# A change to a kernel

A Trainium2 kernel in raw Bass. Each change is traced through the code before it is run; then its result is given, and at the end why.

## The inputs

The reference program's inputs, by name, type and shape:

~~~text
x: float32 [4, 512, 256]
ctx_1024: float32 [4, 64, 256]
L0_attn_q_weight: float32 [256, 16, 16]
L0_attn_v_weight: float32 [256, 16, 16]
L0_attn_out_w: float32 [256, 256]
L0_attn_out_b: float32 [256]
L0_xattn_Wq: float32 [256, 1024]
L0_xattn_bq: float32 [1024]
L0_xattn_Wk: float32 [256, 1024]
L0_xattn_bk: float32 [1024]
L0_xattn_Wv: float32 [256, 1024]
L0_xattn_bv: float32 [1024]
L0_xattn_Wo: float32 [1024, 256]
L0_xattn_bo: float32 [256]
L0_ffn_Ws: float32 [256, 8]
L0_ffn_bs: float32 [8]
L0_ffn_W1: float32 [8, 256, 1024]
L0_ffn_b1: float32 [8, 1024]
L0_ffn_W2: float32 [8, 1024, 256]
L0_ffn_b2: float32 [8, 256]
~~~

## The kernel

This version passes the check below. Parts that the changes do not touch are left out, as marked.

~~~python
def build_program(nc, A, out):
    import concourse.bass as bass
    from concourse import mybir
    from concourse.alu_op_type import AluOpType as ALU
    from contextlib import ExitStack
    import numpy as np
    F32, F32R, BF16 = mybir.dt.float32, mybir.dt.float32r, mybir.dt.bfloat16
    I32, U32 = mybir.dt.int32, mybir.dt.uint32
    ACT = mybir.ActivationFunctionType
    AX = mybir.AxisListType
    P = 128
    T, B, D = A["x"].shape
    ROWS = T * B
    NT = ROWS // P
    NJ = B // P
    MC = D // P
    HS = A["L0_attn_q_weight"].shape[1]
    HD = D // HS
    CB, CK, _ = A["ctx_1024"].shape
    HX = 16
    DK = A["L0_xattn_Wq"].shape[1] // HX
    HK = HX * CK
    NC = HX * DK // P
    E = A["L0_ffn_Ws"].shape[1]
    CAP = ROWS // E
    F = A["L0_ffn_W1"].shape[2]
    FC = F // P
    NH = CAP // P
    PAIRS = [(0, 1), (0, 2), (0, 3), (2, 3), (1, 3), (1, 2)]
    NP = len(PAIRS)
    NBITS = 30
    SEARCHES = NBITS // 2
    LOW_BITS = 14
    HIGH_ROUNDS = (NBITS - LOW_BITS) // 2
    EPS = 1e-5
    NV = 5
# ... lines 37 to 39 left out
    xn3_dram = nc.dram_tensor("xn3_rows", (ROWS, D), F32, kind="Internal").ap()
    xn3_tiles = xn3_dram.rearrange("(i p) d -> p i d", p=P)
    ctx_rows = A["ctx_1024"].rearrange("b k d -> (b k) d").rearrange("(a p) d -> p a d", p=P)
    chunked = lambda w: w.rearrange("(c p) n -> p c n", p=P)
    wq_s = chunked(A["L0_attn_q_weight"].rearrange("m h d -> m (h d)"))
    wv_s = chunked(A["L0_attn_v_weight"].rearrange("m h d -> m (h d)"))
    ow_s = chunked(A["L0_attn_out_w"])
    class At:
        def __init__(self, i, o, size):
            self.i, self.o, self.size = i, o, size
            self.n = i * size + o
        def __add__(self, k):
            return At(self.i, self.o + k, self.size)
        def within(self, count):
            return not isinstance(self.n, int) or 0 <= self.n < count
        @property
        def slot(self):
            return self.o % 2
        @property
        def uses(self):
            return self.i * (self.size // 2) + self.o // 2
        @property
        def group(self):
            return self.i + self.o // self.size
    def wait(eng, sem, value):
        if isinstance(value, int) and value <= 0:
            return
        eng.wait_ge(sem, value)
    class Order:
        def __init__(self, eng, sem):
            self.eng, self.sem, self.base, self.k = eng, sem, 0, 0
        def __call__(self, ins):
            self.k += 1
            ins.then_inc(self.sem, 1)
            self.eng.wait_ge(self.sem, self.base + self.k)
        def enter(self, i, links):
            self.before, self.links = self.base + self.k, links
            self.base, self.k = self.before + i * links, 0
        def leave(self, rounds):
            assert self.k == self.links, f"{self.k} links in the loop's body"
            self.base, self.k = self.before + rounds * self.links, 0
    ctx = ExitStack()
    with ctx:
        sem = lambda name: ctx.enter_context(nc.semaphore(name))
        def region(tensors, stack=None):
            got = [(stack or ctx).enter_context(nc.sbuf_tensor(n, s, d)) for n, s, d in tensors]
            return got if len(got) > 1 else got[0]
        def overlay(*sets):
            def size(tensors):
                return sum(int(np.prod(s[1:])) * (2 if d == BF16 else 4) for _, s, d in tensors)
            order = sorted(range(len(sets)), key=lambda k: size(sets[k]))
            got = {}
            for k in order[:-1]:
                with ExitStack() as turn:
                    got[k] = [turn.enter_context(nc.sbuf_tensor(n, s, d)) for n, s, d in sets[k]]
            got[order[-1]] = [ctx.enter_context(nc.sbuf_tensor(n, s, d)) for n, s, d in sets[order[-1]]]
            return [got[k] for k in range(len(sets))]
        ident, mask16 = region([("ident", [P, P], F32), ("mask16", [P, P], F32)])
        blk_ones, blk_tri = region([("blk_ones", [P, P], BF16), ("blk_tri", [P, P], BF16)])
        one_col = region([("one_col", [P, 2], F32)])
        neg_half = region([("neg_half", [P, NT], F32)])
# ... lines 101 to 103 left out
        stats, mv, rstd = region([("stats", [P, NT, 6], F32), ("mv", [P, NT, 2], F32), ("rstd", [P, NT], F32)])
# ... lines 105 to 118 left out
        (X,), (onehot, iota_rep, xg) = overlay(
            [("X", [P, NT, D], F32)],
            [("onehot", [P, 2, P, NT], BF16), ("iota_rep", [P, P, NT], BF16), ("xg", [P, 2, NH, D], F32)])
# ... lines 122 to 124 left out
        (G_hi, G_lo), (W1_hi, W1_lo), (_, W1_raw) = overlay(
            [("G_hi", [P, MC, CB, HK], F32R), ("G_lo", [P, MC, CB, HK], F32R)],
            [("W1_hi", [P, MC, 4, F], F32R), ("W1_lo", [P, MC, 4, F], F32R)],
            [("beside1", [P, MC, 4, F], F32), ("W1_raw", [P, MC, 4, F], F32)])
        (H_hi, H_lo), attn, (W2_hi, W2_lo), (_, W2_raw) = overlay(
            [("H_hi", [P, CB, NC, D], F32R), ("H_lo", [P, CB, NC, D], F32R)],
            [("xn1", [P, T, D], F32), ("xnT", [P, MC, T, P], F32), ("q", [P, 2, T, D], F32),
             ("dif0", [P, NP, D], F32), ("sq", [P, NP, D], F32), ("acc", [P, T, D], F32),
             ("wqa", [P, MC, D], F32), ("wva", [P, MC, D], F32),
             ("owa", [P, MC, D], F32), ("owT", [P, MC, D], F32), ("Nw", [P, MC, D], F32),
             ("MTs", [P, MC, P], F32), ("dist", [P, NP, HS], F32),
             ("Wk", [P, MC, HK], F32), ("ctx_sb", [P, 2, D], F32), ("bias_raw", [3 * NC, P], F32),
             ("b1_raw", [E * FC, P], F32),
             ("outb_bc", [P, D], F32), ("Wq", [P, MC, HK], F32)],
            [("W2_hi", [P, 4, FC, D], F32R), ("W2_lo", [P, 4, FC, D], F32R)],
            [("beside2", [P, 4, FC, D], F32), ("W2_raw", [P, 4, FC, D], F32)])
        (xn1, xnT, q, dif0, sq, acc, wqa, wva, owa, owT, Nw, MTs, dist, Wk, ctx_sb,
         bias_raw, b1_raw, outb_bc, Wq) = attn
        dif = [dif0[:], Wq[:].rearrange("p a n -> p (a n)")[:, 0:NP * D].rearrange("p (a n) -> p a n", a=NP)]
        (WqT, mixT, _, ctxT, Wv, Wo), late, ffn = overlay(
            [("WqT", [P, NC, D], F32), ("mixT", [P, MC, T, P], F32), ("room", [P, 2 * D], F32),
             ("ctxT", [P, MC, CB * CK], F32), ("Wv", [P, MC, HK], F32),
# ... lines 147 to 161 left out
        bank = lambda i: ctx.enter_context(nc.psum_tensor(f"bank{i}", [P, 512], F32))
        banks = [bank(0), bank(1)]
        q_banks = ctx.enter_context(nc.psum_tensor("q_banks", [P, T, D], F32))
# ... lines 165 to 169 left out
        ld_x = [sem(f"ld_x{j}") for j in range(NJ)]
        ld = {n: sem(f"ld_{n}") for n in ("cols", "ctx", "wqa", "attw", "outb", "small", "wq", "wk", "wv")}
        xn3_stored = sem("xn3_stored")
        x2_stored = sem("x2_stored")
        ident_ready, mask_ready, consts_ready, ones_ready = (
            sem(n) for n in ("ident_ready", "mask_ready", "consts_ready", "ones_ready"))
        pool_order, dve_order = sem("pool_order"), sem("dve_order")
        full = [sem(f"full{b}") for b in range(8)]
        cols_ready, ctxT_ready, owT_ready, MT_ready, Nw_ready = (
            sem(n) for n in ("cols_ready", "ctxT_ready", "owT_ready", "MT_ready", "Nw_ready"))
        WqT_ready, bq_placed, kv_ready = (
            sem(n) for n in ("WqT_ready", "bq_placed", "kv_ready"))
# ... lines 182 to 184 left out
        var1_ready, rstd1_ready, xn1_ready, xnT_ready, q_ready = (
            sem(n) for n in ("var1_ready", "rstd1_ready", "xn1_ready", "xnT_ready", "q_ready"))
# ... lines 187 to 191 left out
        turns = [("ctxT", 4, ctxT_ready, 1), ("owT", 5, owT_ready, 1), ("MT", 6, MT_ready, 1)]
# ... lines 193 to 196 left out
        G_BANKS = (5, 5, 5, 2, 5, 2, 5, 2)
        def KV_turns(c):
            return [(f"KV{c}", 4, V_ready, c + 1)]
        def G_turns(c):
            return [(f"G{c}{m}", G_BANKS[c] + m, G_ready, MC * c + m + 1) for m in range(MC)]
        def block_turns(what, j):
            bank, by = {"T": (0, xnT_ready), "M": (0, mixT_ready), "q": (2, dif_ready), "y": (0, x1_ready)}[what]
            return [(f"{what}{j}{m}", bank + m, by, j + 1 if what == "q" else 2 * j + m + 1) for m in range(2)]
        turns += block_turns("T", 1) + [("WqT2", 5, WqT_ready, 3)] + block_turns("q", 1)
        turns += [("WqT3", 6, WqT_ready, 4)] + KV_turns(0)
        turns += block_turns("T", 2) + G_turns(0) + KV_turns(1) + block_turns("q", 2)
        turns += block_turns("M", 0) + G_turns(1) + block_turns("y", 0)
        turns += block_turns("T", 3) + KV_turns(2) + block_turns("q", 3)
        turns += block_turns("M", 1) + G_turns(2) + block_turns("y", 1)
        turns += KV_turns(3) + G_turns(3) + block_turns("M", 2) + KV_turns(4) + block_turns("y", 2)
# ... lines 212 to 214 left out
        H_BANKS = ((4, 7), (5, 0), (1, 4), (7, 5), (4, 5), (7, 4), (5, 7), (4, 5))
# ... lines 216 to 220 left out
        for what, b, by, count in turns:
# ... lines 222 to 227 left out
        def bank_free(what):
            b, _, before = where[what]
            if before:
                nc.tensor.wait_ge(*before)
            return banks[b]
        def bank_full(eng, what):
            b, n, _ = where[what]
            eng.wait_ge(full[b], n + 1)
            return banks[b]
        def filled(mm, what):
            mm.then_inc(full[where[what][0]], 1)
        block = ctx.enter_context(nc.Block())
        v3 = lambda ap, a: ap.rearrange("p (a n) -> p a n", a=a)
        raw = lambda ap: ap.bitcast(F32)
        by_chunk = lambda bank: v3(bank[:], MC * CB)
        def of_head(G, c, h):
            return G[:].rearrange("p m b n -> p (m b) n")[:, :, c * P + h * DK:c * P + (h + 1) * DK]
        def bias_load(eng, k, name):
            eng.dma_start(bias_raw[k * NC:(k + 1) * NC, :], A[name].rearrange("(c p) -> c p", p=P)).then_inc(ld["cols"], 16)
        def row_broadcast(ap, n):
            return ap.rearrange("(a n) -> a n", a=1).to_broadcast([P, n])
        def sp_part1(sp):
            def load_x(j):
                sp.dma_start(X[:, j::NJ, :], x_rows[:, j::NJ, :]).then_inc(ld_x[j], 16)
            load_x(0)
            sp.dma_start(wqa[:], wq_s).then_inc(ld["wqa"], 16)
            sp.dma_start(ctx_sb[:], ctx_rows).then_inc(ld["ctx"], 16)
            sp.dma_start(owa[:], ow_s).then_inc(ld["attw"], 16)
            sp.dma_start(wva[:], wv_s).then_inc(ld["attw"], 16)
            load_x(1)
            load_x(2)
            sp.dma_start(Wq[:], chunked(A["L0_xattn_Wq"])).then_inc(ld["wq"], 16)
            load_x(3)
            sp.dma_start(Wk[:], chunked(A["L0_xattn_Wk"])).then_inc(ld["wk"], 16)
            sp.dma_start(Wv[:], chunked(A["L0_xattn_Wv"])).then_inc(ld["wv"], 16)
            sp.dma_start(Wo[:], chunked(A["L0_xattn_Wo"])).then_inc(xn3_stored, 16)
        def pool_constants(pool, order):
            g = nc.gpsimd
            g.memset(neg_half[:], -0.5)
            g.memset(eps_col[:], EPS)
            g.memset(neg_one[:], -1.0)
            order(g.memset(ident[:], 0.0))
            g.affine_select(out=ident[:], in_=ident[:], compare_op=ALU.not_equal, fill=1.0, base=0,
                            pattern=[[-1, P]], channel_multiplier=1).then_inc(ident_ready, 1)
        def pool_tables(pool, order):
            g = nc.gpsimd
            order(g.memset(mask16[:], 1.0 / HD ** 0.5))
            m16 = mask16[:].rearrange("p (a n) -> p a n", n=HD)
            order(g.affine_select(out=m16, in_=m16, compare_op=ALU.is_ge, fill=0.0, base=0,
                                  pattern=[[-HD, P // HD], [0, HD]], channel_multiplier=1))
            g.affine_select(out=m16, in_=m16, compare_op=ALU.is_ge, fill=0.0, base=HD - 1,
                            pattern=[[HD, P // HD], [0, HD]], channel_multiplier=-1).then_inc(mask_ready, 1)
        def pool_more_tables(pool, order):
            g = nc.gpsimd
# ... lines 282 to 302 left out
            g.memset(turned[:, 4:5], -1.0)
            g.tensor_scalar(blk_half[:], blk_ones[:], 0.5, None, ALU.mult).then_inc(consts_ready, 1)
        def pool_part1(pool, order):
            g = nc.gpsimd
            def inverse_std(tiles, var_ready, n, done):
                pool.wait_ge(var_ready, n)
                order(g.tensor_scalar(rstd[:, tiles], mv[:, tiles, 1], EPS, None, ALU.add))
                k = len(range(*tiles.indices(NT)))
                order(g.tensor_tensor(rstd[:, tiles], rstd[:, tiles], neg_half[:, 0:k], ALU.pow))
                order(g.tensor_tensor(nmean[:, tiles], mv[:, tiles, 0], rstd[:, tiles], ALU.mult))
                g.tensor_scalar(nmean[:, tiles], nmean[:, tiles], -1.0, None, ALU.mult).then_inc(done, 1)
            inverse_std(slice(0, NT, NJ), var1_ready, 1, rstd1_ready)
            pool_tables(pool, order)
            inverse_std(slice(1, NT, NJ), var1_ready, 2, rstd1_ready)
            pool_more_tables(pool, order)
            for j in range(2, NJ):
                inverse_std(slice(j, NT, NJ), var1_ready, j + 1, rstd1_ready)
            pool.wait_ge(ld["outb"], 16)
            for s in range(NJ):
                if s >= 1:
                    pool.wait_ge(scaled, s)
                    g.tensor_tensor(acc[:], acc[:], q[:, (s - 1) % 2], ALU.add).then_inc(mixed, 1)
                pool.wait_ge(xn1_ready, T * (s + 1))
                g.tensor_tensor(X[:, s::NJ, :], X[:, s::NJ, :],
                                outb_bc[:].unsqueeze(1).to_broadcast([P, T, D]), ALU.add).then_inc(xb_ready, 1)
                pool.wait_ge(weighted, s + 1)
                if s >= 1:
                    pool.wait_ge(full[1], where[f"M{s - 1}1"][1] + 1)
                pair_sums(g, dif[s % 2], order).then_inc(summed, 1)
            pool.wait_ge(scaled, NJ)
            g.tensor_tensor(acc[:], acc[:], q[:, (NJ - 1) % 2], ALU.add).then_inc(mixed, 1)
            for j in range(NJ):
                inverse_std(slice(j, NT, NJ), var2_ready, j + 1, rstd2_ready)
        def pair_sums(eng, w, order):
            order(eng.tensor_tensor(acc[:, 0:4:3, :], w[:, 0:3:2, :], w[:, 1:4:2, :], ALU.add))
            order(eng.tensor_tensor(acc[:, 1:3, :], w[:, 5:6, :].to_broadcast([P, 2, D]), w[:, 4:0:-3, :], ALU.add))
            order(eng.tensor_tensor(acc[:, 0:4:3, :], acc[:, 0:4:3, :], w[:, 2:5:2, :], ALU.add))
            return eng.tensor_tensor(acc[:, 1:3, :], acc[:, 1:3, :], w[:, 0:4:3, :], ALU.subtract)
        def act_part1(act):
            a = nc.scalar
            def normalise(j):
                act.wait_ge(rstd1_ready, j + 1)
                if j >= 1:
                    act.wait_ge(full[1], where[f"T{j - 1}1"][1] + 1)
                for t in range(T):
                    i = t * NJ + j
                    a.activation(xn1[:, t], X[:, i], ACT.Identity, bias=nmean[:, i:i + 1],
                                 scale=rstd[:, i:i + 1]).then_inc(xn1_ready, 1)
            def xnT_evac(j):
                for m in range(MC):
                    ps = bank_full(act, f"T{j}{m}")
                    a.activation(xnT[:, m], v3(ps[:], T), ACT.Copy).then_inc(xnT_ready, 1)
            def q_evac(j, *halves):
                if j >= 2:
                    act.wait_ge(mixed, j - 1)
                for m in halves or range(2):
                    ps = bank_full(act, f"q{j}{m}")
                    a.activation(q[:, j % 2, 2 * m:2 * m + 2], v3(ps[:], 2), ACT.Copy).then_inc(q_ready, 1)
            def squares(j):
                act.wait_ge(dif_ready, j + 1)
                if j >= 1:
                    act.wait_ge(dist_ready, j)
                a.activation(sq[:], dif[j % 2], ACT.Square).then_inc(sq_ready, 1)
            def weights_of(j):
                act.wait_ge(dist_ready, j + 1)
                if j >= 1:
                    act.wait_ge(weighted, j)
                    act.wait_ge(scaled, j)
                a.activation(ex[:, NP], dist[:, 0], ACT.Exp, scale=-1.0 / HD ** 0.5)
                a.activation(ex[:, 0:NP], dist[:], ACT.Exp, scale=-1.0 / HD ** 0.5).then_inc(ex_ready, 1)
            def K_evac(c):
                ps = bank_full(act, f"KV{c}")
                if c >= 2:
                    b, n, _ = where[f"G{c - 2}1"]
                    act.wait_ge(full[b], n + 1)
                a.activation(kT[:, c % 2], ps[:, 0:CB * CK], ACT.Identity,
                             bias=bias_cols[:, NC + c:NC + c + 1]).then_inc(kv_ready, 1)
            def V_evac(c):
                ps = bank_full(act, f"KV{c}")
                a.activation(V_T[:, c], v3(ps[:, CB * CK:2 * CB * CK], CB), ACT.Identity,
                             bias=bias_cols[:, 2 * NC + c:2 * NC + c + 1]).then_inc(V_ready, 1)
            def KV_evac(c):
                K_evac(c)
                V_evac(c)
            def mixT_evac(j):
                for m in range(MC):
                    ps = bank_full(act, f"M{j}{m}")
                    a.activation(mixT[:, m], v3(ps[:], T), ACT.Copy).then_inc(mixT_ready, 1)
            def G_evac(c):
                for h in range(2):
                    ps = bank_full(act, f"G{c}{h}")
                    a.activation(of_head(G_hi, c, h), by_chunk(ps), ACT.Copy, scale=DK ** -0.5).then_inc(G_hi_ready, 1)
            act.wait_ge(ident_ready, 1)
            a.activation(warm[:], ident[:, 0:1], ACT.Exp)
            for k, name in enumerate(("L0_xattn_bq", "L0_xattn_bk", "L0_xattn_bv")):
                bias_load(act, k, name)
            act.dma_start(b1_raw[:], A["L0_ffn_b1"].rearrange("e (c p) -> (e c) p", p=P)).then_inc(ld["cols"], 16)
            act.dma_start(outb_bc[:], row_broadcast(A["L0_attn_out_b"], D)).then_inc(ld["outb"], 16)
            normalise(0)
            act.dma_start(bo_bc[:], row_broadcast(A["L0_xattn_bo"], D)).then_inc(ld["small"], 16)
            act.dma_start(bs_bc[:], row_broadcast(A["L0_ffn_bs"], E)).then_inc(ld["small"], 16)
            act.dma_start(ws_sb[:], chunked(A["L0_ffn_Ws"])).then_inc(ld["small"], 16)
            act.wait_ge(ld_x[0], 16)
            ps = bank_full(act, "ctxT")
            a.activation(ctxT[:], v3(ps[:], MC), ACT.Copy).then_inc(ctxT_ready, 1)
            ps = bank_full(act, "owT")
            a.activation(owT[:], v3(ps[:], MC), ACT.Copy).then_inc(owT_ready, 1)
            xnT_evac(0)
            normalise(1)
            q_evac(0)
            ps = bank_full(act, "cols")
            a.activation(bias_cols[:], ps[:, 0:3 * NC], ACT.Copy).then_inc(cols_ready, 1)
            a.activation(b1_cols[:], ps[:, 32:32 + E * FC], ACT.Copy).then_inc(cols_ready, 1)
            ps = bank_full(act, "N")
            a.activation(Nw[:], v3(ps[:], MC), ACT.Copy).then_inc(Nw_ready, 1)
            squares(0)
            xnT_evac(1)
            weights_of(0)
            q_evac(1)
            normalise(2)
            KV_evac(0)
            squares(1)
            xnT_evac(2)
            G_evac(0)
            weights_of(1)
            KV_evac(1)
            q_evac(2)
            mixT_evac(0)
            G_evac(1)
            normalise(3)
            squares(2)
            xnT_evac(3)
            weights_of(2)
            KV_evac(2)
            q_evac(3)
# ... lines 438 to 453 left out
        def dve_part1(dve, order):
            v = nc.vector
            def statistics(j, var_ready):
                for t in range(T):
                    ins = v.bn_stats(stats[:, t * NJ + j, :], X[:, t * NJ + j, :])
                order(ins)
                for t in range(T):
                    ins = v.bn_aggr(mv[:, t * NJ + j, :], stats[:, t * NJ + j, :])
                ins.then_inc(var_ready, 1)
            def low_parts(c):
                for h in range(2):
                    ps = bank_full(dve, f"G{c}{h}")
                    dve.wait_ge(G_hi_ready, 2 * c + h + 1)
                    v.scalar_tensor_tensor(out=of_head(G_lo, c, h), in0=by_chunk(ps), scalar=DK ** -0.5,
                                           in1=raw(of_head(G_hi, c, h)), op0=ALU.mult,
                                           op1=ALU.subtract).then_inc(G_ready, 1)
            def WqT_evac(k):
                ps = v3(bank_full(dve, f"WqT{k}")[:], 2)
                for c in range(2):
                    ins = v.tensor_scalar(WqT[:, 2 * k + c, 0:D - 1], ps[:, c, 0:D - 1], ps[:, c, D - 1:D], None,
                                          ALU.subtract)
                ins.then_inc(WqT_ready, 1)
            def add_residual(j):
                dve.wait_ge(xb_ready, j + 1)
                for m in range(2):
                    ps = bank_full(dve, f"y{j}{m}")
                    rows = X[:, 2 * m * NJ + j:(2 * m + 1) * NJ + j + 1:NJ, :]
                    v.tensor_tensor(rows, v3(ps[:], 2), rows, ALU.add).then_inc(x1_ready, 1)
            def statistics2(j):
                dve.wait_ge(x1_ready, 2 * (j + 1))
                statistics(j, var2_ready)
            def scale(j):
                dve.wait_ge(summed, j + 1)
                v.tensor_tensor(by_head(acc[:]), by_head(acc[:]),
                                rden.rearrange("p a h -> p (a h)").unsqueeze(2).to_broadcast([P, T * HS, HD]),
                                ALU.mult).then_inc(scaled, 1)
            by_head = lambda ap: ap.rearrange("p a (h d) -> p (a h) d", d=HD)
            def differences(s):
                Q, w = q[:, s % 2], dif[s % 2]
                dve.wait_ge(q_ready, 2 * (s + 1))
                if s == 1:
                    bank_full(dve, "WqT3")
                v.tensor_tensor(w[:, 0:3], q_banks[:, 1:4], Q[:, 0:1].to_broadcast([P, 3, D]), ALU.subtract)
                v.tensor_tensor(w[:, 3:5], q_banks[:, 3:4].to_broadcast([P, 2, D]), Q[:, 2:0:-1], ALU.subtract)
                v.tensor_tensor(w[:, 5:6], q_banks[:, 2:3], Q[:, 1:2], ALU.subtract).then_inc(dif_ready, 1)
            def distances(s):
                dve.wait_ge(sq_ready, s + 1)
                if s >= 1:
                    dve.wait_ge(ex_ready, s)
                v.tensor_reduce(dist[:].rearrange("p a h -> p (a h)"),
                                sq[:].rearrange("p a (h d) -> p (a h) d", d=HD), AX.X, ALU.add).then_inc(dist_ready, 1)
            def weigh(s):
                dve.wait_ge(ex_ready, s + 1)
                for t, first, step in ((0, 0, 1), (1, 4, 1), (2, 1, 2), (3, 2, 1)):
                    ins = v.tensor_reduce(den[:, t], ex[:, first:first + 2 * step + 1:step].rearrange("p a h -> p h a"),
                                          AX.X, ALU.add)
                order(ins)
                order(v.tensor_scalar(den, den, 1.0, None, ALU.add))
                order(v.reciprocal(rden, den))
                v.tensor_scalar(rden[:, 2:4], rden[:, 2:4], -1.0, None, ALU.mult)
                w = dif[s % 2]
                v.tensor_tensor(by_head(w), by_head(w),
                                ex[:, 0:NP].rearrange("p a h -> p (a h)").unsqueeze(2).to_broadcast([P, NP * HS, HD]),
                                ALU.mult).then_inc(weighted, 1)
            for j in range(NJ):
                dve.wait_ge(ld_x[j], 16)
                statistics(j, var1_ready)
                if j == 1:
                    dve.wait_ge(mask_ready, 1)
                    ps = bank_full(dve, "MT")
                    v.tensor_tensor(MTs[:], v3(ps[:, 0:MC * P], MC), mask16[:].unsqueeze(1).to_broadcast([P, MC, P]),
                                    ALU.mult).then_inc(MT_ready, 1)
            differences(0)
            dve.wait_ge(cols_ready, 1)
            v.tensor_copy(WqT[:, :, D - 1], bias_cols[:, 0:NC]).then_inc(bq_placed, 1)
            WqT_evac(0)
            distances(0)
            WqT_evac(1)
            weigh(0)
            differences(1)
            WqT_evac(2)
            WqT_evac(3)
            distances(1)
            scale(0)
            low_parts(0)
            weigh(1)
            differences(2)
            add_residual(0)
            distances(2)
            scale(1)
            low_parts(1)
# ... lines 545 to 563 left out
            dve.wait_ge(consts_ready, 1)
            v.memset(masks[:, 0:1], ((1 << NBITS) - 1) ^ ((1 << LOW_BITS) - 1))
            v.memset(masks[:, 1:2], (1 << LOW_BITS) - 1).then_inc(ones_ready, 1)
        def pe_part1(pe):
            t = nc.tensor
            def xn_transpose(j):
                pe.wait_ge(xn1_ready, T * (j + 1))
                for m in range(MC):
                    ps = bank_free(f"T{j}{m}")
                    for r in range(T):
                        mm = t.transpose(ps[:, r * P:(r + 1) * P], xn1[:, r, m * P:(m + 1) * P], ident[:])
                    filled(mm, f"T{j}{m}")
            def q_product(j):
                pe.wait_ge(xnT_ready, MC * (j + 1))
                for m in range(2):
                    ps = bank_free(f"q{j}{m}")
                    for r in (2 * m, 2 * m + 1):
                        for c in range(MC):
                            mm = t.matmul(ps[:, (r % 2) * D:(r % 2 + 1) * D], xnT[:, c, r], wqa[:, c],
                                          start=c == 0, stop=c == MC - 1)
                    filled(mm, f"q{j}{m}")
            def mix_transpose(j):
                pe.wait_ge(mixed, j + 1)
                for m in range(MC):
                    ps = bank_free(f"M{j}{m}")
                    for r in range(T):
                        mm = t.transpose(ps[:, r * P:(r + 1) * P], acc[:, r, m * P:(m + 1) * P], ident[:])
                    filled(mm, f"M{j}{m}")
            def y_product(j):
                pe.wait_ge(mixT_ready, MC * (j + 1))
                for m in range(2):
                    ps = bank_free(f"y{j}{m}")
                    for r in (2 * m, 2 * m + 1):
                        for c in range(MC):
                            mm = t.matmul(ps[:, (r % 2) * D:(r % 2 + 1) * D], mixT[:, c, r], Nw[:, c],
                                          start=c == 0, stop=c == MC - 1)
                    filled(mm, f"y{j}{m}")
            def WqT_transpose(k):
                ps = bank_free(f"WqT{k}")
                for c in (2 * k, 2 * k + 1):
                    for m in range(MC):
                        o = (c % 2) * D + m * P
                        mm = t.transpose(ps[:, o:o + P], Wq[:, m, c * P:(c + 1) * P], ident[:])
                filled(mm, f"WqT{k}")
            def KV_product(c):
                ps = bank_free(f"KV{c}")
                for o, W in ((0, Wk), (CB * CK, Wv)):
                    for m in range(MC):
                        mm = t.matmul(ps[:, o:o + CB * CK], W[:, m, c * P:(c + 1) * P], ctxT[:, m],
                                      start=m == 0, stop=m == MC - 1)
                filled(mm, f"KV{c}")
            def G_product(c):
                pe.wait_ge(WqT_ready, c // 2 + 1)
                pe.wait_ge(kv_ready, c + 1)
                ps = [bank_free(f"G{c}{h}") for h in range(2)]
                for m in range(MC):
                    for h in range(2):
                        rows = slice(h * DK, (h + 1) * DK)
                        mm = t.matmul(ps[h][:, m * CB * CK:(m + 1) * CB * CK], WqT[rows, c, m * P:(m + 1) * P],
                                      kT[rows, c % 2], start=True, stop=True)
                        if m == MC - 1:
                            filled(mm, f"G{c}{h}")
            pe.wait_ge(ident_ready, 1)
            pe.wait_ge(ld["ctx"], 16)
            ps = bank_free("ctxT")
            for m in range(MC):
                for k in range(2):
                    o = m * CB * CK + k * P
                    mm = t.transpose(ps[:, o:o + P], ctx_sb[:, k, m * P:(m + 1) * P], ident[:])
            filled(mm, "ctxT")
            pe.wait_ge(ld["attw"], 32)
            ps = bank_free("owT")
            for m in range(MC):
                for k in range(MC):
                    mm = t.transpose(ps[:, m * D + k * P:m * D + (k + 1) * P], owa[:, k, m * P:(m + 1) * P], ident[:])
            filled(mm, "owT")
            pe.wait_ge(ld["wqa"], 16)
            ps = bank_free("MT")
            for m in range(MC):
                for k in range(MC):
                    s = slice(m * P, (m + 1) * P)
                    mm = t.matmul(ps[:, s], wva[:, k, s], wqa[:, k, s], start=k == 0, stop=k == MC - 1)
            filled(mm, "MT")
            xn_transpose(0)
            q_product(0)
            pe.wait_ge(ld["cols"], 64)
            ps = bank_free("cols")
            t.transpose(ps[:, 0:3 * NC], bias_raw[:], ident[0:3 * NC, 0:3 * NC])
            filled(t.transpose(ps[:, 32:32 + E * FC], b1_raw[:], ident[0:E * FC, 0:E * FC]), "cols")
            pe.wait_ge(ld["wq"], 16)
            WqT_transpose(0)
            WqT_transpose(1)
            pe.wait_ge(MT_ready, 1)
            pe.wait_ge(owT_ready, 1)
            ps = bank_free("N")
            for m in range(MC):
                mm = t.matmul(ps[:, m * D:(m + 1) * D], MTs[:, m], owT[:, m], start=True, stop=True)
            filled(mm, "N")
            xn_transpose(1)
            WqT_transpose(2)
            q_product(1)
            WqT_transpose(3)
            pe.wait_ge(ld["wk"], 16)
            pe.wait_ge(ld["wv"], 16)
            pe.wait_ge(ctxT_ready, 1)
            KV_product(0)
            pe.wait_ge(bq_placed, 1)
            xn_transpose(2)
            G_product(0)
            KV_product(1)
            q_product(2)
            mix_transpose(0)
            G_product(1)
            pe.wait_ge(Nw_ready, 1)
            y_product(0)
            xn_transpose(3)
            KV_product(2)
            q_product(3)
            mix_transpose(1)
# ... lines 683 to 698 left out
        LEAD_T, LEAD, LAG = 3, 2, 1
        steps = lambda a, b: [At(0, k, NJ) for k in range(a, b)]
        DONE = LAG + 1
        STEPS = steps(-LEAD_T, NT + DONE)
        H_STEPS = STEPS[:LEAD_T + 1]
        H_BEFORE, H_BEFORE_ACT, H_BEFORE_EXP = ((0, 1), (2, 3), (4, 5), (6, 7)), ((0, 1), (2, 3), (5,), (7,)), {-2: 4, -1: 6}
        def run_steps(step, H_chunk=None, H_before=H_BEFORE):
            for nth, k in enumerate(STEPS):
                for c in H_before[nth] if H_chunk and k in H_STEPS else ():
                    H_chunk(c)
                step(k)
        def sc(slot):
            return [banks[2 * slot], banks[2 * slot + 1]]
# ... lines 712 to 725 left out
        def act_H(act):
            a = nc.scalar
            def H_chunk(c):
                for m in range(2):
                    ps = bank_full(act, f"H{c}{m}")
                    a.activation(H_hi[:, 2 * m:2 * m + 2, c], v3(ps[:], 2), ACT.Copy).then_inc(H_hi_ready, 1)
            return H_chunk
        def dve_H(dve):
            def H_chunk(c):
                for m in range(2):
                    ps = bank_full(dve, f"H{c}{m}")
                    dve.wait_ge(H_hi_ready, 2 * c + m + 1)
                    nc.vector.tensor_tensor(H_lo[:, 2 * m:2 * m + 2, c], v3(ps[:], 2), raw(H_hi[:, 2 * m:2 * m + 2, c]),
                                            ALU.subtract).then_inc(H_ready, 1)
            return H_chunk
# ... lines 741 to 747 left out
        def product3(out_ps, hi, lo, rhs_hi, rhs_lo, first, last_one):
            t = nc.tensor
            t.matmul(out_ps, hi, rhs_hi, start=first, stop=False)
            t.matmul(out_ps, hi, rhs_lo, start=False, stop=False)
            return t.matmul(out_ps, lo, rhs_hi, start=False, stop=last_one)
# ... lines 753 to 876 left out
        PLACES = 4
# ... lines 878 to 880 left out
        def load_W1(sp, e):
            sp.dma_start(W1_raw[:, :, e % PLACES],
                         A["L0_ffn_W1"][e].rearrange("(c p) f -> p c f", p=P)).then_inc(W1_loaded[e % PLACES], 16)
        def load_W2(sp, e):
            sp.dma_start(W2_raw[:, e % PLACES],
                         A["L0_ffn_W2"][e].rearrange("(c p) d -> p c d", p=P)).then_inc(W2_loaded[e % PLACES], 16)
        def half(nth):
            e, j = nth // 4, nth % 4
            W = slice(j, j + 1) if j < 2 else slice((j - 2) * FC // 2, (j - 1) * FC // 2)
            return e, j, W
        def halves_at(k):
            return (k.n - NJ,) if NJ <= k.n < NT else ()
# ... lines 893 to 903 left out
        def W_low(pool, nth):
            e, j, part = half(nth)
            p = e % PLACES
            W, hi, lo, hi_ready, ready = ((W1_raw, W1_hi, W1_lo, W1_hi_ready, W1_ready) if j < 2 else
                                          (W2_raw, W2_hi, W2_lo, W2_hi_ready, W2_ready))
            at = (slice(None), part, p) if j < 2 else (slice(None), p, part)
            pool.wait_ge(hi_ready, 2 * e + j % 2 + 1)
            nc.gpsimd.tensor_tensor(lo[at], W[at], raw(hi[at]), ALU.subtract).then_inc(ready, 1)
# ... lines 912 to 920 left out
            def PT_low():
                for g in range(2):
                    dve.wait_ge(PT_hi_ready, 2 * cur.n + g + 1)
                    c = slice(4 * g, 4 * g + 4)
                    v.tensor_tensor(PT_lo[:, cur.slot, c], v3(banks[4 + g][:], 4), raw(PT_hi[:, cur.slot, c]),
                                    ALU.subtract).then_inc(PT_ready, 1)
# ... lines 927 to 982 left out
        def pe_part2(pe):
            pe.wait_ge(ones_ready, 1)
            pe.wait_ge(ld["small"], 48)
            run_steps(lambda k: pe_step(pe, k), H_chunk=pe_H(pe))
# ... lines 987 to 999 left out
        def dve_part2(dve, order):
            run_steps(lambda k: dve_step(dve, k, order), H_chunk=dve_H(dve))
        def pool_part2(pool, order):
            pool.wait_ge(ld["small"], 48)
            run_steps(lambda k: pool_step(pool, k, order))
# ... lines 1005 to 1012 left out
        def wait_W1(eng, e):
            if e < PLACES - 1:
                eng.wait_ge(W1_ready, 2 * (e + 1))
            else:
                eng.wait_ge(W1_late, e - PLACES + 2)
        def wait_W2(eng, e):
            if e < PLACES - 1:
                eng.wait_ge(W2_ready, 2 * (e + 1))
            else:
                eng.wait_ge(W2_late, e - PLACES + 2)
# ... lines 1023 to 1096 left out
        def split_vals(a, b, order):
            v = nc.vector
            both = second[:, a:b].unsqueeze(3).to_broadcast([P, b - a, NT, NV])
            order(v.tensor_tensor(vals_h[:, a:b, :, 1], vals[:, a:b], both, ALU.mult))
            v.tensor_tensor(vals_h[:, a:b, :, 0], vals[:, a:b], vals_h[:, a:b, :, 1], ALU.subtract)
# ... lines 1102 to 1162 left out
        EXPERTS = [At(0, e, 2) for e in range(E)]
        LISTS_AHEAD = 4
        FIRST_LISTS = [At(0, e, 2) for e in range(LISTS_AHEAD)]
# ... lines 1166 to 1177 left out
            def list_of(x):
                pe.wait_ge(onehot_ready, x.n + 1)
                wait(pe, gates_ready, x.n)
                for i in range(NT):
                    mm = t.matmul(banks[5][:, 0:NH * NV], onehot[:, x.slot, :, i],
                                  vals_h[:, x.n, i].rearrange("p h v -> p (h v)"), start=i == 0, stop=i == NT - 1)
                mm.then_inc(list_full, 1)
# ... lines 1185 to 1234 left out
            def xgT_high(x):
                e, s = x.n, x.slot
                act.wait_ge(xgT_full, e + 1)
                wait(act, up_full, (FC // 2) * (e - 1))
                a.activation(xgT_hi[:, s], v3(banks[4][:], MC), ACT.Copy).then_inc(xgT_hi_ready, 1)
# ... lines 1240 to 1292 left out
        def dve_part4(dve, order):
# ... lines 1294 to 1306 left out
            LOW_AT = [[(1, 3)], [(2, 3)], [(1, 4), (2, 4)], [(1, 5)], [(2, 5), (1, 6)], [(2, 6), (1, 7)], [(2, 7)], []]
            def W_low_late(layer, e):
                p = e % PLACES
                W, hi, lo, hi_ready, late = ((W1_raw, W1_hi, W1_lo, W1_hi_ready, W1_late) if layer == 1 else
                                             (W2_raw, W2_hi, W2_lo, W2_hi_ready, W2_late))
                dve.wait_ge(hi_ready, 2 * (e + 1))
                at = (slice(None), slice(None), p) if layer == 1 else (slice(None), p)
                v.tensor_tensor(lo[at], W[at], raw(hi[at]), ALU.subtract).then_inc(late, 1)
            def onehot_of(x):
                wait(dve, list_full, x.n - 1)
                v.tensor_tensor(onehot[:, x.slot], posm[:, x.n].unsqueeze(1).to_broadcast([P, P, NT]), iota_rep[:],
                                ALU.is_equal).then_inc(onehot_ready, 1)
            def read_list(x):
                e, s = x.n, x.slot
                dve.wait_ge(list_full, e + 1)
                order(v.tensor_copy(list_sb[:, s], v3(banks[5][:, 0:NH * NV], NH)))
                v.scalar_tensor_tensor(out=idx[:, e], in0=list_sb[:, s, :, 0], scalar=float(P), in1=list_sb[:, s, :, 1],
                                       op0=ALU.mult, op1=ALU.add).then_inc(idx_ready, 1)
                v.tensor_reduce(gates[:, e], list_sb[:, s, :, 2:NV], AX.X, ALU.add).then_inc(gates_ready, 1)
            def xgT_low(x):
                e, s = x.n, x.slot
                dve.wait_ge(xgT_hi_ready, e + 1)
                v.tensor_tensor(xgT_lo[:, s], v3(banks[4][:], MC), raw(xgT_hi[:, s]), ALU.subtract).then_inc(xgT_ready, 1)
# ... lines 1330 to 1367 left out
        def _(sp):
            sp_part1(sp)
            sp_part2(sp)
            sp_part4(sp)
        @block.gpsimd
        def _(pool):
            order = Order(pool, pool_order)
            pool_constants(pool, order)
            pool_part1(pool, order)
            pool_part2(pool, order)
            pool_part3(pool, order)
            pool_part4(pool, order)
        @block.scalar
        def _(act):
            act_part1(act)
            act_part2(act)
            act_part3(act)
            act_part4(act)
        @block.vector
        def _(dve):
            order = Order(dve, dve_order)
            dve_part1(dve, order)
            dve_part2(dve, order)
            dve_part3(dve, order)
            dve_part4(dve, order)
        @block.tensor
        def _(pe):
            pe_part1(pe)
            pe_part2(pe)
            pe_part3(pe)
            pe_part4(pe)
def kernel(**inputs):
# ... lines 1400 to 1405 left out
    for name, a in inputs.items():
        a = np.ascontiguousarray(a)
        arrays[f"in_{name}"] = a
        A[name] = nc.dram_tensor(f"in_{name}", a.shape, mybir.dt.from_np(a.dtype), kind="ExternalInput").ap()
    out = nc.dram_tensor("out_x", inputs["x"].shape, mybir.dt.float32, kind="ExternalOutput").ap()
# ... lines 1411 to 1413 left out
~~~

## The check

Each version is built for the chip and then run in the instruction-level simulator with its race detector on. The run must end, and the outputs must be finite and agree with the reference within bounds. A version can fail by a data race, a semaphore race, a deadlock, NaN or inf, wrong values, a read of memory that it has not written, or a refusal by the build. The simulator fills memory that was never written with NaN and refuses most reads of bytes that still belong to an earlier tile. The race detector takes semaphore waits and drains, with what follows from them, as order. Queue order serves between TensorE's matmuls and transposes, except in the row-tile case below; on another engine it does not order a compute instruction's write after an earlier compute instruction's read, whatever the distance. It also counts as data races, when nothing orders them, two engines on one PSUM bank and 32-partition quadrant, reads included; two matmuls from different row tiles of one tiling mode into one bank and quadrant; and two Pool instructions in which different Q7 cores both read or both write the same 16 partitions, the cores being counted from each operand's start partition. A wait on an engine's compute instruction covers its earlier compute instructions. Most reads of SBUF or PSUM bytes last written under another tensor's name are refused, padding included.

## Change 1, to the kernel above

~~~diff
--- before.py
+++ after.py
@@ -173,7 +173,7 @@
         x2_stored = sem("x2_stored")
         ident_ready, mask_ready, consts_ready, ones_ready = (
             sem(n) for n in ("ident_ready", "mask_ready", "consts_ready", "ones_ready"))
-        pool_order, dve_order = sem("pool_order"), sem("dve_order")
+        pool_order, dve_order, powers = sem("pool_order"), sem("dve_order"), sem("powers")
         full = [sem(f"full{b}") for b in range(8)]
         cols_ready, ctxT_ready, owT_ready, MT_ready, Nw_ready = (
             sem(n) for n in ("cols_ready", "ctxT_ready", "owT_ready", "MT_ready", "Nw_ready"))
@@ -202,10 +202,9 @@
         def block_turns(what, j):
             bank, by = {"T": (0, xnT_ready), "M": (0, mixT_ready), "q": (2, dif_ready), "y": (0, x1_ready)}[what]
             return [(f"{what}{j}{m}", bank + m, by, j + 1 if what == "q" else 2 * j + m + 1) for m in range(2)]
-        turns += block_turns("T", 1) + [("WqT2", 5, WqT_ready, 3)] + block_turns("q", 1)
-        turns += [("WqT3", 6, WqT_ready, 4)] + KV_turns(0)
-        turns += block_turns("T", 2) + G_turns(0) + KV_turns(1) + block_turns("q", 2)
-        turns += block_turns("M", 0) + G_turns(1) + block_turns("y", 0)
+        turns += block_turns("T", 1) + block_turns("q", 1) + [("WqT2", 5, WqT_ready, 3)] + KV_turns(0)
+        turns += block_turns("T", 2) + [("WqT3", 6, WqT_ready, 4)] + block_turns("q", 2)
+        turns += G_turns(0) + KV_turns(1) + block_turns("M", 0) + block_turns("y", 0) + G_turns(1)
         turns += block_turns("T", 3) + KV_turns(2) + block_turns("q", 3)
         turns += block_turns("M", 1) + G_turns(2) + block_turns("y", 1)
         turns += KV_turns(3) + G_turns(3) + block_turns("M", 2) + KV_turns(4) + block_turns("y", 2)
@@ -251,10 +250,10 @@
                 sp.dma_start(X[:, j::NJ, :], x_rows[:, j::NJ, :]).then_inc(ld_x[j], 16)
             load_x(0)
             sp.dma_start(wqa[:], wq_s).then_inc(ld["wqa"], 16)
+            load_x(1)
             sp.dma_start(ctx_sb[:], ctx_rows).then_inc(ld["ctx"], 16)
             sp.dma_start(owa[:], ow_s).then_inc(ld["attw"], 16)
             sp.dma_start(wva[:], wv_s).then_inc(ld["attw"], 16)
-            load_x(1)
             load_x(2)
             sp.dma_start(Wq[:], chunked(A["L0_xattn_Wq"])).then_inc(ld["wq"], 16)
             load_x(3)
@@ -304,11 +303,15 @@
             g.tensor_scalar(blk_half[:], blk_ones[:], 0.5, None, ALU.mult).then_inc(consts_ready, 1)
         def pool_part1(pool, order):
             g = nc.gpsimd
+            def self_wait(powers, count=[0]):
+                count[0] += 1
+                pool.wait_ge(powers, count[0])
             def inverse_std(tiles, var_ready, n, done):
                 pool.wait_ge(var_ready, n)
                 order(g.tensor_scalar(rstd[:, tiles], mv[:, tiles, 1], EPS, None, ALU.add))
                 k = len(range(*tiles.indices(NT)))
-                order(g.tensor_tensor(rstd[:, tiles], rstd[:, tiles], neg_half[:, 0:k], ALU.pow))
+                g.tensor_tensor(rstd[:, tiles], rstd[:, tiles], neg_half[:, 0:k], ALU.pow).then_inc(powers, 1)
+                self_wait(powers)
                 order(g.tensor_tensor(nmean[:, tiles], mv[:, tiles, 0], rstd[:, tiles], ALU.mult))
                 g.tensor_scalar(nmean[:, tiles], nmean[:, tiles], -1.0, None, ALU.mult).then_inc(done, 1)
             inverse_std(slice(0, NT, NJ), var1_ready, 1, rstd1_ready)
@@ -340,11 +343,11 @@
             return eng.tensor_tensor(acc[:, 1:3, :], acc[:, 1:3, :], w[:, 0:4:3, :], ALU.subtract)
         def act_part1(act):
             a = nc.scalar
-            def normalise(j):
+            def normalise(j, tiles=range(T)):
                 act.wait_ge(rstd1_ready, j + 1)
                 if j >= 1:
                     act.wait_ge(full[1], where[f"T{j - 1}1"][1] + 1)
-                for t in range(T):
+                for t in tiles:
                     i = t * NJ + j
                     a.activation(xn1[:, t], X[:, i], ACT.Identity, bias=nmean[:, i:i + 1],
                                  scale=rstd[:, i:i + 1]).then_inc(xn1_ready, 1)
@@ -398,39 +401,41 @@
                 bias_load(act, k, name)
             act.dma_start(b1_raw[:], A["L0_ffn_b1"].rearrange("e (c p) -> (e c) p", p=P)).then_inc(ld["cols"], 16)
             act.dma_start(outb_bc[:], row_broadcast(A["L0_attn_out_b"], D)).then_inc(ld["outb"], 16)
-            normalise(0)
+            normalise(0, (0,))
             act.dma_start(bo_bc[:], row_broadcast(A["L0_xattn_bo"], D)).then_inc(ld["small"], 16)
             act.dma_start(bs_bc[:], row_broadcast(A["L0_ffn_bs"], E)).then_inc(ld["small"], 16)
             act.dma_start(ws_sb[:], chunked(A["L0_ffn_Ws"])).then_inc(ld["small"], 16)
             act.wait_ge(ld_x[0], 16)
+            xnT_evac(0)
             ps = bank_full(act, "ctxT")
             a.activation(ctxT[:], v3(ps[:], MC), ACT.Copy).then_inc(ctxT_ready, 1)
+            q_evac(0, 0)
+            normalise(1, (0, 1))
+            q_evac(0, 1)
+            normalise(1, (2, 3))
             ps = bank_full(act, "owT")
             a.activation(owT[:], v3(ps[:], MC), ACT.Copy).then_inc(owT_ready, 1)
-            xnT_evac(0)
-            normalise(1)
-            q_evac(0)
             ps = bank_full(act, "cols")
             a.activation(bias_cols[:], ps[:, 0:3 * NC], ACT.Copy).then_inc(cols_ready, 1)
             a.activation(b1_cols[:], ps[:, 32:32 + E * FC], ACT.Copy).then_inc(cols_ready, 1)
-            ps = bank_full(act, "N")
-            a.activation(Nw[:], v3(ps[:], MC), ACT.Copy).then_inc(Nw_ready, 1)
             squares(0)
             xnT_evac(1)
             weights_of(0)
             q_evac(1)
             normalise(2)
+            ps = bank_full(act, "N")
+            a.activation(Nw[:], v3(ps[:], MC), ACT.Copy).then_inc(Nw_ready, 1)
             KV_evac(0)
             squares(1)
             xnT_evac(2)
+            weights_of(1)
             G_evac(0)
-            weights_of(1)
             KV_evac(1)
             q_evac(2)
             mixT_evac(0)
-            G_evac(1)
             normalise(3)
             squares(2)
+            G_evac(1)
             xnT_evac(3)
             weights_of(2)
             KV_evac(2)
@@ -491,8 +496,6 @@
             def differences(s):
                 Q, w = q[:, s % 2], dif[s % 2]
                 dve.wait_ge(q_ready, 2 * (s + 1))
-                if s == 1:
-                    bank_full(dve, "WqT3")
                 v.tensor_tensor(w[:, 0:3], q_banks[:, 1:4], Q[:, 0:1].to_broadcast([P, 3, D]), ALU.subtract)
                 v.tensor_tensor(w[:, 3:5], q_banks[:, 3:4].to_broadcast([P, 2, D]), Q[:, 2:0:-1], ALU.subtract)
                 v.tensor_tensor(w[:, 5:6], q_banks[:, 2:3], Q[:, 1:2], ALU.subtract).then_inc(dif_ready, 1)
@@ -515,29 +518,37 @@
                 v.tensor_tensor(by_head(w), by_head(w),
                                 ex[:, 0:NP].rearrange("p a h -> p (a h)").unsqueeze(2).to_broadcast([P, NP * HS, HD]),
                                 ALU.mult).then_inc(weighted, 1)
-            for j in range(NJ):
+            dve.wait_ge(ld_x[0], 16)
+            statistics(0, var1_ready)
+            dve.wait_ge(powers, 1)
+            for t in range(1, T):
+                i = t * NJ
+                v.tensor_scalar(xn1[:, t], X[:, i], mv[:, i, 0:1], rstd[:, i:i + 1], ALU.subtract,
+                                ALU.mult).then_inc(xn1_ready, 1)
+            for j in (1, 2):
                 dve.wait_ge(ld_x[j], 16)
                 statistics(j, var1_ready)
-                if j == 1:
-                    dve.wait_ge(mask_ready, 1)
-                    ps = bank_full(dve, "MT")
-                    v.tensor_tensor(MTs[:], v3(ps[:, 0:MC * P], MC), mask16[:].unsqueeze(1).to_broadcast([P, MC, P]),
-                                    ALU.mult).then_inc(MT_ready, 1)
             differences(0)
+            dve.wait_ge(ld_x[3], 16)
+            statistics(3, var1_ready)
+            distances(0)
+            dve.wait_ge(mask_ready, 1)
+            ps = bank_full(dve, "MT")
+            v.tensor_tensor(MTs[:], v3(ps[:, 0:MC * P], MC), mask16[:].unsqueeze(1).to_broadcast([P, MC, P]),
+                            ALU.mult).then_inc(MT_ready, 1)
             dve.wait_ge(cols_ready, 1)
             v.tensor_copy(WqT[:, :, D - 1], bias_cols[:, 0:NC]).then_inc(bq_placed, 1)
             WqT_evac(0)
-            distances(0)
-            WqT_evac(1)
             weigh(0)
             differences(1)
+            WqT_evac(1)
             WqT_evac(2)
+            distances(1)
             WqT_evac(3)
-            distances(1)
             scale(0)
-            low_parts(0)
             weigh(1)
             differences(2)
+            low_parts(0)
             add_residual(0)
             distances(2)
             scale(1)
@@ -564,6 +575,7 @@
             dve.wait_ge(consts_ready, 1)
             v.memset(masks[:, 0:1], ((1 << NBITS) - 1) ^ ((1 << LOW_BITS) - 1))
             v.memset(masks[:, 1:2], (1 << LOW_BITS) - 1).then_inc(ones_ready, 1)
+        WARM_UP = 34
         def pe_part1(pe):
             t = nc.tensor
             def xn_transpose(j):
@@ -624,6 +636,9 @@
                         if m == MC - 1:
                             filled(mm, f"G{c}{h}")
             pe.wait_ge(ident_ready, 1)
+            for _ in range(WARM_UP):
+                t.matmul(banks[7][:, 0:P], ident[:], ident[:], start=True, stop=True)
+            xn_transpose(0)
             pe.wait_ge(ld["ctx"], 16)
             ps = bank_free("ctxT")
             for m in range(MC):
@@ -631,27 +646,28 @@
                     o = m * CB * CK + k * P
                     mm = t.transpose(ps[:, o:o + P], ctx_sb[:, k, m * P:(m + 1) * P], ident[:])
             filled(mm, "ctxT")
+            pe.wait_ge(ld["wqa"], 16)
+            q_product(0)
             pe.wait_ge(ld["attw"], 32)
             ps = bank_free("owT")
             for m in range(MC):
                 for k in range(MC):
                     mm = t.transpose(ps[:, m * D + k * P:m * D + (k + 1) * P], owa[:, k, m * P:(m + 1) * P], ident[:])
             filled(mm, "owT")
-            pe.wait_ge(ld["wqa"], 16)
             ps = bank_free("MT")
             for m in range(MC):
                 for k in range(MC):
                     s = slice(m * P, (m + 1) * P)
                     mm = t.matmul(ps[:, s], wva[:, k, s], wqa[:, k, s], start=k == 0, stop=k == MC - 1)
             filled(mm, "MT")
-            xn_transpose(0)
-            q_product(0)
+            xn_transpose(1)
             pe.wait_ge(ld["cols"], 64)
             ps = bank_free("cols")
             t.transpose(ps[:, 0:3 * NC], bias_raw[:], ident[0:3 * NC, 0:3 * NC])
             filled(t.transpose(ps[:, 32:32 + E * FC], b1_raw[:], ident[0:E * FC, 0:E * FC]), "cols")
             pe.wait_ge(ld["wq"], 16)
             WqT_transpose(0)
+            q_product(1)
             WqT_transpose(1)
             pe.wait_ge(MT_ready, 1)
             pe.wait_ge(owT_ready, 1)
@@ -659,23 +675,21 @@
             for m in range(MC):
                 mm = t.matmul(ps[:, m * D:(m + 1) * D], MTs[:, m], owT[:, m], start=True, stop=True)
             filled(mm, "N")
-            xn_transpose(1)
             WqT_transpose(2)
-            q_product(1)
-            WqT_transpose(3)
             pe.wait_ge(ld["wk"], 16)
             pe.wait_ge(ld["wv"], 16)
             pe.wait_ge(ctxT_ready, 1)
             KV_product(0)
+            xn_transpose(2)
+            WqT_transpose(3)
+            q_product(2)
             pe.wait_ge(bq_placed, 1)
-            xn_transpose(2)
             G_product(0)
             KV_product(1)
-            q_product(2)
             mix_transpose(0)
-            G_product(1)
             pe.wait_ge(Nw_ready, 1)
             y_product(0)
+            G_product(1)
             xn_transpose(3)
             KV_product(2)
             q_product(3)
~~~

### Trace

1. The diff, hunk by hunk.
 - `powers` is a new semaphore.
 - `turns` is reordered: q1 before WqT2; WqT3 after T2; G0 and KV1 after q2; M0 and y0 before G1.
 - SP issues `load_x(1)` earlier.
 - Pool: the `pow` increments `powers`, and `self_wait` waits on it.
 - `normalise` takes `tiles`.
 - ACT order: `normalise(0, (0,))`, early `xnT_evac(0)`, split q0 evacuation, later owT, N and G evacuations.
 - `differences`: the lines `if s == 1: bank_full(dve, "WqT3")` go.
 - DVE: writes `xn1[:, 1:4]` of block 0; the statistics loop is unrolled; MT moves after `distances(0)`; WqT evacuations and `low_parts(0)` move.
 - PE: 34 warm-up matmuls into `banks[7]`; the order of transposes and products changes.

2. `powers`. Each `inverse_std` adds 1 and `self_wait` asks for 1, 2, ... up to 8 over var1 and var2. The default list is made once, when `pool_part1` defines the function, so the counts match. DVE asks `dve.wait_ge(powers, 1)`, which only Pool's first `pow` can meet first. Is `rstd[:, 0::NJ]` stable while DVE reads it? The following Pool operations of block 0 write `nmean`, and block 1 writes other columns of `rstd`. Through the var1 round it closes on the column slices; the var2 round writes these columns again, but behind Pool's wait on `var2_ready`, a later DVE increment that covers these reads.

3. `xn1` of block 0. ACT adds 1 (t=0) and DVE adds 3 (t=1..3), in all 4 = `T * (0 + 1)`. Could an ACT increment of block 1 stand in for a DVE one? `normalise(1, ...)` waits `full[1]` for T01, and PE fills that only after `xn1_ready` reached 4. The counts stay unmixed. Both formulas agree: `(x - mean) * rstd` against `x * rstd + nmean`. The two pointer scalars are both F32, so of the same dtype, as the Trainium skill requires (VectorE: Perf Modes).

4. Split halves. `q_evac(0, 0)` has `halves = (0,)`, a non-empty tuple, so m=0 only; `q_evac(0, 1)` does m=1. `q_ready` reaches 2 after both. `normalise(1, (0, 1))` and `(2, 3)` give four increments. The counts are whole.

5. Warm-up. `ident` is complete at `ident_ready` 1. The output `banks[7][:, 0:P]` is 128 columns with `start=True`. PE's later writes to the bank come from the same PE queue, where the skill's PSUM page has matmuls complete in order. No reader is added. Closed as far as PE's writes go.

6. The turns against PE issue. PE: T0, ctxT, q0, owT, MT, T1, cols, WqT0, q1, WqT1, N, WqT2, KV0, T2, WqT3, q2, G0, KV1, M0, y0, G1. The list for banks 0 and 1 is T1, T2, M0, y0, T3, as issued; for banks 2 and 3 q1, q2; bank 5 WqT2, G0, G1; bank 6 WqT3, G0, G1; bank 4 KV0, KV1. They agree. The banks of cols, WqT0, WqT1 and N are in lines left out.

7. Is there a cycle on the printed waits? ACT `squares(0)` needs `dif_ready` 1, and DVE `differences(0)` needs `q_ready` 2, which ACT gave before. `distances(0)` needs `sq_ready` 1; ACT reaches `squares(0)` after the cols evacuation; PE reaches cols after T1, which needs `normalise(1)`. MT then follows `distances(0)`. Had cols been put on bank 6, it would need `MT_ready` and close a cycle; that bank is left out and nothing rests on it.
 Onward: N waits `MT_ready` 1, available. `weights_of(1)` needs `scaled` 1; `scale(0)` follows `WqT_evac(3)`, whose transpose PE issues after T2 and KV0, and ACT has evacuated KV0 and T2 before `weights_of(1)`. `differences(2)` needs `q_ready` 6, reached after `G_evac(0)` and `KV_evac(1)`. `low_parts(0)` gives `G_ready` 2, which G1 needs; `G_evac(1)` comes after `squares(2)`, which only needs `dif_ready` 3 and `dist_ready` 2. No cycle appears on the printed lines.

8. The removed wait in `differences`. Which bytes does s=1 write? `w = dif[s % 2]` is `dif[1]`, and the unchanged definition is `dif = [dif0[:], Wq[:].rearrange("p a n -> p (a n)")[:, 0:NP * D]...]`. So `differences(1)` writes the first `6 * D` elements per partition of `Wq`. With T = 4 and T·D·4 bytes in `q_banks`, and `v3(ps[:], 2)` giving D columns from 512, D = 256 and MC = 2, so 1536 elements are written. `Wq` is `[P, MC, HK]`, and NC = 8 since WqT takes k = 0..3 with two chunks each and Wo/K/V turns run through eight H chunks; HX·DK = 1024. The row holds 2048 elements: m=0 at 0..1023, m=1 at 1024..2047. All of m=0 and columns 0..511 of m=1 are overwritten.

9. Who reads `Wq`? `WqT_transpose(k)` reads `Wq[:, m, c * P:(c + 1) * P]` for c = 2k, 2k+1. For k=1, m=0 that is elements 256..511; for k=2, 512..767; k=3, 768..1023. All lie inside the written part. Are those reads finished, or ordered, before `differences(1)`?
 The remaining wait is `q_ready` 4, from `q_evac(1)`, which waits for the fill of q11. PE fills q11 in `q_product(1)`, issued after `WqT_transpose(0)` and before `WqT_transpose(1)`. So only k=0 is covered.

10. Does another DVE wait cover k=1..3? Before `differences(1)` stand `WqT_evac(0)` (full of WqT0) and `weigh(0)` (`ex_ready` 1, from `weights_of(0)`, before `q_evac(1)` on ACT). `WqT_evac(1)`, `WqT_evac(2)` and `WqT_evac(3)`, the waits that name those fills, all come after `differences(1)` in the DVE stream. None covers them.

11. Could PE's read be ordered after the write instead? For WqT1, PE waits only on its bank's previous user. `differences(1)` and what follows give `dif_ready` 2 and then `WqT_ready` 2; the latter is WqT1's own evacuation and so cannot free its bank beforehand. `dif_ready` 2 frees q banks for q2, which PE issues later. The earlier releases, such as `MT_ready` 1, `owT_ready` 1 or `WqT_ready` 1, precede `differences(1)`. So WqT1's read and the DVE write have no order either way: both are released by the completion of `q_product(1)`. If a transpose comes after the write, it also takes differences for weights, spoiling G.

12. The `q_banks` reads of `differences(1)` are still covered by `q_ready` 4, and `low_parts(0)` still waits for fills and `G_hi_ready`. These add nothing.

13. Weighing: the certain fault is the write of `dif[1]` over `Wq` while `WqT_transpose(1)` may read it. No printed wait orders the pair, so the race detector should report it. Wrong values for k=2, 3 would follow later. The unseen cols bank is a lesser doubt for a deadlock. The forecast is a data race.

Verdict before the run: it fails with a data race (chance of passing: 3 in 100).

### Result

The version failed with a data race.

~~~text
RaceCondition: Single-core race (core 0)
WRITE(Wq) without proper synchronization with prior op READ(Wq) which is PE instruction #85, but this WRITE is only synchronized with PE instructions through #84.
Prior Instruction I-2678 :  PE Matmult wait:S[MT_ready]>=1 out=[dt.float32@bank6_set:[[512, 128], [1, 128]]] in=[dt.float32@ident_set:[[128, 128], [1, 128]], dt.float32@Wq_set+256:[[2048, 128], [1, 128]]] start_tensor_calc=True stop_tensor_calc=True is_transpose=True tile_size=(128, 128) tile_position=(0, 0) 
Current Instruction I-1490 : DVE TensorTensor wait:S[q_ready]>=4 out=[dt.float32@Wq_set:[[2048, 128], [1, 768]]] in=[dt.float32@q_banks_set+256:[[1024, 128], [1, 768]], dt.float32@q_set+1024:[[2048, 128], [0, 3], [1, 256]]] op=AluOpType.subtract 
~~~

## Trying a fix

Step 9 found it: the message's `Wq_set+256` read, PE #85, opens `WqT_transpose(1)`; `q_ready` 4 orders `differences(1)`'s write only through #84. While `dif[1]` lies on `Wq`, the repair must order that write after `WqT_transpose(3)`, PE's last reader of `Wq`; placing it behind `WqT_evac(3)` supplies that wait.

~~~diff
--- before.py
+++ after.py
@@ -541,9 +541,9 @@
             WqT_evac(0)
             weigh(0)
-            differences(1)
             WqT_evac(1)
             WqT_evac(2)
+            WqT_evac(3)
+            differences(1)
             distances(1)
-            WqT_evac(3)
             scale(0)
             weigh(1)
~~~

`WqT_evac(3)` waits for the fill of WqT3, which covers PE's earlier reads of `Wq`, so `differences(1)` then writes free bytes. The new risk is a cycle: PE reaches WqT3 after KV0 and T2, which need `normalise(2)` and likely the N evacuation. ACT issues both before `squares(1)`, so neither needs `dif_ready` 2. Counts do not change; the left-out turns and a second, hidden fault remain the doubt. Chance of passing: 85 in 100.

The patched version passed the check.

The run confirms that `differences(1)` behind `WqT_evac(3)` removes the race and closes no cycle; it does not show a chip, on which the patched version was not run. The patch cures the fault. It gives up the change's early `differences(1)`, ahead of `WqT_evac(1)` to `WqT_evac(3)` in the DVE stream. Restoring `bank_full(dve, "WqT3")`, with only `WqT_evac(1)` and `WqT_evac(2)` moved ahead, is another place, untested. "likely the N evacuation" guesses at left-out turns.

## Why change 1 failed

By the check, a semaphore wait gives order between engines only for what it covers. Before the change `bank_full(dve, "WqT3")` held `differences(1)` until the last transpose of `Wq` was filled.

A chip would be harmed (not run): the Trainium skill's architecture page says unsynchronized access is a real hazard. WqT3 must also wait for WqT1's evacuation, which followed `differences(1)`, so its m = 0 reads take overwritten data.

The trace in hindsight. The forecast of the trace was right. Steps 8 to 10 decided it.

Step 11 is false in "both are released by the completion of `q_product(1)`": I-2678 carries `MT_ready` >= 1, and PE does not wait for that completion there. The finding of no order stands.

Step 13's "k=2, 3" is certain only for k = 3; what k = 2 waits for rests on left-out turns. The patched version has neither, since the write comes after the last transpose of `Wq`.

Steps 6 and 7 left open the bank of cols. The message settles that it is not bank 6: WqT1, issued after cols, still waits there on `MT_ready`. That puts WqT1 on bank 6 and rules it out for WqT0; the banks of WqT0 and N otherwise stay open.

To carry over. When a change drops a wait before a write, or moves work past what the remaining waits cover, list every tensor that shares the written bytes and check that the waits that remain, or queue order where it serves, cover each one's earlier reads and writes.
